# MLP phase: weight loads split into two streams, normalised-token tiles moved between pools, next group prepared one step earlier, first step's PSUM tiles spread over more banks

A Trainium2 kernel in Tile, reviewed for correctness before it was run.

## The reference

~~~python
import numpy as np
import jax
import jax.numpy as jnp
def _softmax(x, axis=-1):
    return jax.nn.softmax(x, axis=axis)
def _gelu(x):
    return jax.nn.gelu(x, approximate=True)
def _silu(x):
    return jax.nn.silu(x)
def _sigmoid(x):
    return jax.nn.sigmoid(x)
def _layernorm(x, axis=-1, eps=1e-05):
    m = jnp.mean(x, axis=axis, keepdims=True)
    v = jnp.var(x, axis=axis, keepdims=True)
    return (x - m) / jnp.sqrt(v + eps)
def _scatter_add(tgt, idx, src, axis=0):
    return tgt.at[idx].add(src)
def _segment_sum(src, seg, n):
    return jax.ops.segment_sum(src, seg, n)
kernel_name = 'mk_xattn_seq_d2_seqx_r4_a7b5fe'
def setup_inputs(seed: int=0):
    np.random.seed(seed)
    _w = jnp.asarray
    def _rec_inputs():
        import jax
        import jax.numpy as jnp
        _rk = jax.random.key(seed)
        x = -0.0002928 + 1 * jax.random.normal(jax.random.fold_in(_rk, 1), (16, 128, 512), jnp.float32)
        _lenS = 128 - jax.random.randint(jax.random.fold_in(_rk, 7), (16,), 0, max(1, 128 // 4) + 1, jnp.int32)
        _lenS2 = 128 - jax.random.randint(jax.random.fold_in(_rk, 8), (16,), 0, max(1, 128 // 4) + 1, jnp.int32)
        _ctx_2048P = jax.random.normal(jax.random.fold_in(_rk, 11), (16, 16, 512), jnp.float32)
        _ctx_2048c = jax.random.dirichlet(jax.random.fold_in(_rk, 511), 0.3 * jnp.ones((16,), jnp.float32), (16, 128))
        _ctx_2048t = jnp.einsum('bsk,bkd->bsd', _ctx_2048c, _ctx_2048P)
        _ctx_2048t = _ctx_2048t * jax.lax.rsqrt(jnp.mean(jnp.square(_ctx_2048t)) + 1e-12) * 0.953939
        ctx_2048 = -1.39393e-06 + 0.999914 * (_ctx_2048t + 0.3 * jax.random.normal(jax.random.fold_in(_rk, 611), (16, 128, 512), jnp.float32))
        _validS = jnp.arange(128)[None, :] < _lenS[:, None]
        _validS2 = jnp.arange(128)[None, :] < _lenS2[:, None]
        _causal = jnp.tril(jnp.ones((128, 128), dtype=bool))
        mask_1x1xSxS2_fc1 = jnp.where(jnp.broadcast_to(_validS2[0:1, None, None, :], (1, 1, 128, 128)), 1.0, 0.0).astype(jnp.float32)
        mask_Bx1xSxS2_ff1 = jnp.where(jnp.ones((16, 1, 128, 128), dtype=bool), 1.0, 0.0).astype(jnp.float32)
        mask_BxS2_bf1 = jnp.ones((16, 128), dtype=bool)
        return (x, ctx_2048, mask_1x1xSxS2_fc1, mask_Bx1xSxS2_ff1, mask_BxS2_bf1)
    x, ctx_2048, mask_1x1xSxS2_fc1, mask_Bx1xSxS2_ff1, mask_BxS2_bf1 = _rec_inputs()
    def _L0_xattn_setup():
        import jax, jax.numpy as jnp
        import numpy as np
        H = 512
        NH = 16
        HD = H // NH
        EPS = 1e-05
        def gelu(x):
            return 0.5 * x * (1.0 + jnp.tanh(0.7978845608028654 * x * (1.0 + 0.044715 * x * x)))
        def layernorm(x, scale, bias):
            m = jnp.mean(x, axis=-1, keepdims=True)
            v = jnp.mean(jnp.square(x - m), axis=-1, keepdims=True)
            return (x - m) * jax.lax.rsqrt(v + EPS) * scale + bias
        def split_heads(x):
            b, s, _ = x.shape
            return x.reshape(b, s, NH, HD).transpose(0, 2, 1, 3)
        def merge_heads(x):
            b, nh, s, hd = x.shape
            return x.transpose(0, 2, 1, 3).reshape(b, s, nh * hd)
        def attention(q, k, v, mask):
            scores = jnp.einsum('bhqd,bhkd->bhqk', q, k) / jnp.sqrt(jnp.float32(HD))
            scores = scores * mask - 10000.0 * (1.0 - mask)
            probs = jax.nn.softmax(scores, axis=-1)
            return jnp.einsum('bhqk,bhkd->bhqd', probs, v)
        key = jax.random.key(seed)
        ks = jax.random.split(key, 16)
        b, s, t = (2, 256, 256)
        w = lambda k, i, o: jax.random.normal(k, (i, o), jnp.float32) * 0.02
        inp = {'hidden_states': jax.random.normal(ks[0], (b, s, H), jnp.float32), 'encoder_states': jax.random.normal(ks[1], (b, t, H), jnp.float32), 'ltor_mask': jnp.tril(jnp.ones((1, 1, s, s), jnp.float32)), 'cross_mask': jnp.ones((b, 1, s, t), jnp.float32), 'ln1_s': jnp.ones((H,), jnp.float32), 'ln1_b': jnp.zeros((H,), jnp.float32), 'w_qkv': w(ks[2], H, 3 * H), 'b_qkv': jnp.zeros((3 * H,), jnp.float32), 'w_ao': w(ks[3], H, H), 'b_ao': jnp.zeros((H,), jnp.float32), 'ln2_s': jnp.ones((H,), jnp.float32), 'ln2_b': jnp.zeros((H,), jnp.float32), 'w_q': w(ks[4], H, H), 'b_q': jnp.zeros((H,), jnp.float32), 'w_kv': w(ks[5], H, 2 * H), 'b_kv': jnp.zeros((2 * H,), jnp.float32), 'w_co': w(ks[6], H, H), 'b_co': jnp.zeros((H,), jnp.float32), 'ln3_s': jnp.ones((H,), jnp.float32), 'ln3_b': jnp.zeros((H,), jnp.float32), 'w1': w(ks[7], H, 4 * H), 'b1': jnp.zeros((4 * H,), jnp.float32), 'w2': w(ks[8], 4 * H, H), 'b2': jnp.zeros((H,), jnp.float32)}
        return inp
    _L0_xattn_all = _L0_xattn_setup()
    _L0_xattn_in = {k: v for k, v in _L0_xattn_all.items() if k in ('ln1_s', 'ln1_b', 'w_qkv', 'b_qkv', 'w_ao', 'b_ao', 'ln2_s', 'ln2_b', 'w_q', 'b_q', 'w_kv', 'b_kv', 'w_co', 'b_co', 'ln3_s', 'ln3_b', 'w1', 'b1', 'w2', 'b2')}
    del _L0_xattn_all
    def _L1_xattn_setup():
        import jax, jax.numpy as jnp
        import numpy as np
        HIDDEN = 512
        HEADS = 16
        HEAD_DIM = HIDDEN // HEADS
        LN_EPS = 1e-05
        GATE_INIT = 0.5
        def _layer_norm(x, gamma, beta):
            mu = jnp.mean(x, axis=-1, keepdims=True)
            var = jnp.mean(jnp.square(x - mu), axis=-1, keepdims=True)
            return (x - mu) * jax.lax.rsqrt(var + LN_EPS) * gamma + beta
        key = jax.random.key(seed)
        ks = jax.random.split(key, 8)
        B, T_TEXT, T_AUDIO = (4, 512, 375)
        s = 0.02
        return {'hidden_states': jax.random.normal(ks[0], (B, T_TEXT, HIDDEN), jnp.float32), 'audio_kv': jax.random.normal(ks[1], (B, T_AUDIO, HIDDEN), jnp.float32), 'audio_attention_mask': jnp.ones((B, T_AUDIO), dtype=bool), 'Wq': jax.random.normal(ks[2], (HIDDEN, HIDDEN), jnp.float32) * s, 'Wk': jax.random.normal(ks[3], (HIDDEN, HIDDEN), jnp.float32) * s, 'Wv': jax.random.normal(ks[4], (HIDDEN, HIDDEN), jnp.float32) * s, 'Wo': jax.random.normal(ks[5], (HIDDEN, HIDDEN), jnp.float32) * s, 'ln_gamma': jnp.ones((HIDDEN,), jnp.float32), 'ln_beta': jnp.zeros((HIDDEN,), jnp.float32), 'gate': jnp.array([GATE_INIT], jnp.float32)}
    _L1_xattn_all = _L1_xattn_setup()
    _L1_xattn_in = {k: v for k, v in _L1_xattn_all.items() if k in ('Wq', 'Wk', 'Wv', 'Wo', 'ln_gamma', 'ln_beta', 'gate')}
    del _L1_xattn_all
    return {'x': x, 'ctx_2048': ctx_2048, 'mask_1x1xSxS2_fc1': mask_1x1xSxS2_fc1, 'mask_Bx1xSxS2_ff1': mask_Bx1xSxS2_ff1, 'mask_BxS2_bf1': mask_BxS2_bf1, 'L0_xattn_ln1_s': _L0_xattn_in['ln1_s'], 'L0_xattn_ln1_b': _L0_xattn_in['ln1_b'], 'L0_xattn_w_qkv': _L0_xattn_in['w_qkv'], 'L0_xattn_b_qkv': _L0_xattn_in['b_qkv'], 'L0_xattn_w_ao': _L0_xattn_in['w_ao'], 'L0_xattn_b_ao': _L0_xattn_in['b_ao'], 'L0_xattn_ln2_s': _L0_xattn_in['ln2_s'], 'L0_xattn_ln2_b': _L0_xattn_in['ln2_b'], 'L0_xattn_w_q': _L0_xattn_in['w_q'], 'L0_xattn_b_q': _L0_xattn_in['b_q'], 'L0_xattn_w_kv': _L0_xattn_in['w_kv'], 'L0_xattn_b_kv': _L0_xattn_in['b_kv'], 'L0_xattn_w_co': _L0_xattn_in['w_co'], 'L0_xattn_b_co': _L0_xattn_in['b_co'], 'L0_xattn_ln3_s': _L0_xattn_in['ln3_s'], 'L0_xattn_ln3_b': _L0_xattn_in['ln3_b'], 'L0_xattn_w1': _L0_xattn_in['w1'], 'L0_xattn_b1': _L0_xattn_in['b1'], 'L0_xattn_w2': _L0_xattn_in['w2'], 'L0_xattn_b2': _L0_xattn_in['b2'], 'L1_xattn_Wq': _L1_xattn_in['Wq'], 'L1_xattn_Wk': _L1_xattn_in['Wk'], 'L1_xattn_Wv': _L1_xattn_in['Wv'], 'L1_xattn_Wo': _L1_xattn_in['Wo'], 'L1_xattn_ln_gamma': _L1_xattn_in['ln_gamma'], 'L1_xattn_ln_beta': _L1_xattn_in['ln_beta'], 'L1_xattn_gate': _L1_xattn_in['gate']}
def reference(x, ctx_2048, mask_1x1xSxS2_fc1, mask_Bx1xSxS2_ff1, mask_BxS2_bf1, L0_xattn_ln1_s, L0_xattn_ln1_b, L0_xattn_w_qkv, L0_xattn_b_qkv, L0_xattn_w_ao, L0_xattn_b_ao, L0_xattn_ln2_s, L0_xattn_ln2_b, L0_xattn_w_q, L0_xattn_b_q, L0_xattn_w_kv, L0_xattn_b_kv, L0_xattn_w_co, L0_xattn_b_co, L0_xattn_ln3_s, L0_xattn_ln3_b, L0_xattn_w1, L0_xattn_b1, L0_xattn_w2, L0_xattn_b2, L1_xattn_Wq, L1_xattn_Wk, L1_xattn_Wv, L1_xattn_Wo, L1_xattn_ln_gamma, L1_xattn_ln_beta, L1_xattn_gate):
    import jax
    import jax.numpy as jnp
    def _L0_xattn_ref(hidden_states, encoder_states, ltor_mask, cross_mask, ln1_s, ln1_b, w_qkv, b_qkv, w_ao, b_ao, ln2_s, ln2_b, w_q, b_q, w_kv, b_kv, w_co, b_co, ln3_s, ln3_b, w1, b1, w2, b2):
        import jax, jax.numpy as jnp
        import numpy as np
        H = 512
        NH = 16
        HD = H // NH
        EPS = 1e-05
        def gelu(x):
            return 0.5 * x * (1.0 + jnp.tanh(0.7978845608028654 * x * (1.0 + 0.044715 * x * x)))
        def layernorm(x, scale, bias):
            m = jnp.mean(x, axis=-1, keepdims=True)
            v = jnp.mean(jnp.square(x - m), axis=-1, keepdims=True)
            return (x - m) * jax.lax.rsqrt(v + EPS) * scale + bias
        def split_heads(x):
            b, s, _ = x.shape
            return x.reshape(b, s, NH, HD).transpose(0, 2, 1, 3)
        def merge_heads(x):
            b, nh, s, hd = x.shape
            return x.transpose(0, 2, 1, 3).reshape(b, s, nh * hd)
        def attention(q, k, v, mask):
            scores = jnp.einsum('bhqd,bhkd->bhqk', q, k) / jnp.sqrt(jnp.float32(HD))
            scores = scores * mask - 10000.0 * (1.0 - mask)
            probs = jax.nn.softmax(scores, axis=-1)
            return jnp.einsum('bhqk,bhkd->bhqd', probs, v)
        ln_out = layernorm(hidden_states, ln1_s, ln1_b)
        qkv = ln_out @ w_qkv + b_qkv
        q, k, v = jnp.split(qkv, 3, axis=-1)
        ctx = merge_heads(attention(split_heads(q), split_heads(k), split_heads(v), ltor_mask))
        attn_out = ctx @ w_ao + b_ao
        x = hidden_states + attn_out
        ln_out = layernorm(x, ln2_s, ln2_b)
        q = ln_out @ w_q + b_q
        kv = encoder_states @ w_kv + b_kv
        k, v = jnp.split(kv, 2, axis=-1)
        ctx = merge_heads(attention(split_heads(q), split_heads(k), split_heads(v), cross_mask))
        cross_out = ctx @ w_co + b_co
        x = x + cross_out
        ln_out = layernorm(x, ln3_s, ln3_b)
        mlp_out = gelu(ln_out @ w1 + b1) @ w2 + b2
        return x + mlp_out
    def _L1_xattn_ref(hidden_states, audio_kv, audio_attention_mask, Wq, Wk, Wv, Wo, ln_gamma, ln_beta, gate):
        import jax, jax.numpy as jnp
        import numpy as np
        HIDDEN = 512
        HEADS = 16
        HEAD_DIM = HIDDEN // HEADS
        LN_EPS = 1e-05
        GATE_INIT = 0.5
        def _layer_norm(x, gamma, beta):
            mu = jnp.mean(x, axis=-1, keepdims=True)
            var = jnp.mean(jnp.square(x - mu), axis=-1, keepdims=True)
            return (x - mu) * jax.lax.rsqrt(var + LN_EPS) * gamma + beta
        B, Tt, D = hidden_states.shape
        Ta = audio_kv.shape[1]
        scale = HEAD_DIM ** (-0.5)
        a = _layer_norm(audio_kv, ln_gamma, ln_beta)
        Q = (hidden_states @ Wq.T).reshape(B, Tt, HEADS, HEAD_DIM).transpose(0, 2, 1, 3)
        K = (a @ Wk.T).reshape(B, Ta, HEADS, HEAD_DIM).transpose(0, 2, 1, 3)
        V = (a @ Wv.T).reshape(B, Ta, HEADS, HEAD_DIM).transpose(0, 2, 1, 3)
        scores = jnp.einsum('bhtd,bhsd->bhts', Q, K) * scale
        mask = audio_attention_mask[:, None, None, :]
        scores = jnp.where(mask, scores, jnp.float32(-jnp.inf))
        attn = jax.nn.softmax(scores, axis=-1)
        out = jnp.einsum('bhts,bhsd->bhtd', attn, V)
        out = out.transpose(0, 2, 1, 3).reshape(B, Tt, D)
        out = out @ Wo.T
        return hidden_states + jnp.tanh(gate) * out
    x = _L0_xattn_ref(x, ctx_2048, mask_1x1xSxS2_fc1, mask_Bx1xSxS2_ff1, L0_xattn_ln1_s, L0_xattn_ln1_b, L0_xattn_w_qkv, L0_xattn_b_qkv, L0_xattn_w_ao, L0_xattn_b_ao, L0_xattn_ln2_s, L0_xattn_ln2_b, L0_xattn_w_q, L0_xattn_b_q, L0_xattn_w_kv, L0_xattn_b_kv, L0_xattn_w_co, L0_xattn_b_co, L0_xattn_ln3_s, L0_xattn_ln3_b, L0_xattn_w1, L0_xattn_b1, L0_xattn_w2, L0_xattn_b2)
    x = _L1_xattn_ref(x, ctx_2048, mask_BxS2_bf1, L1_xattn_Wq, L1_xattn_Wk, L1_xattn_Wv, L1_xattn_Wo, L1_xattn_ln_gamma, L1_xattn_ln_beta, L1_xattn_gate)
    return x
_drawn_inputs = setup_inputs
def setup_inputs(seed=0):
    import zlib
    import numpy as np
    out = dict(_drawn_inputs(seed))
    spreads = {'L0_xattn_ln1_s': (1.0, 0.2),
     'L0_xattn_ln1_b': (0.0, 0.418),
     'L0_xattn_b_qkv': (0.0, 0.1),
     'L0_xattn_b_ao': (0.0, 0.1),
     'L0_xattn_ln2_s': (1.0, 0.6),
     'L0_xattn_ln2_b': (0.0, 2.0),
     'L0_xattn_b_q': (0.0, 2.0),
     'L0_xattn_b_kv': (0.0, 0.1),
     'L0_xattn_b_co': (0.0, 0.1),
     'L0_xattn_ln3_s': (1.0, 0.2),
     'L0_xattn_ln3_b': (0.0, 0.337),
     'L0_xattn_b1': (0.0, 0.1),
     'L0_xattn_b2': (0.0, 0.1),
     'L1_xattn_ln_gamma': (1.0, 0.6),
     'L1_xattn_ln_beta': (0.0, 0.8)}
    factors = {'L0_xattn_w_q': 64.0, 'L1_xattn_Wq': 8.0, 'L1_xattn_Wk': 8.0}
    for name, (base, spread) in spreads.items():
        noise = np.random.default_rng([zlib.crc32(name.encode()), seed]).standard_normal(out[name].shape)
        drawn = base * np.exp(spread * noise) if base else spread * noise
        out[name] = jnp.asarray(drawn.astype(out[name].dtype))
    for name, factor in factors.items():
        out[name] = (out[name] * factor).astype(out[name].dtype)
    return out
~~~

## The kernel before

This version passed the check below.

~~~python
import math
from collections import deque
from contextlib import ExitStack
import concourse.bass as bass
import concourse.tile as tile
from concourse import mybir
from concourse.masks import make_identity
from concourse._compat import with_exitstack
F32 = mybir.dt.float32
U8 = mybir.dt.uint8
AF = mybir.ActivationFunctionType
ALU = mybir.AluOpType
AX = mybir.AxisListType
P = 128
NB = 16
S = 128
H = 512
NH = 16
HD = 32
KC = H // P
GB = 4
NG = NB // GB
TG = GB * S
NF = 4 * H // P
EPS = 1e-5
SCALE = 1.0 / math.sqrt(HD)
MASKED = 1e30
@with_exitstack
def decoder_then_gated_cross_attention(ctx: ExitStack, tc: tile.TileContext, a: dict, out: bass.AP):
    nc = tc.nc
    cpool = ctx.enter_context(tc.tile_pool(name="const", bufs=1))
    wpool = ctx.enter_context(tc.tile_pool(name="weights", bufs=6))
    work = ctx.enter_context(tc.tile_pool(name="work", bufs=1))
    psum = ctx.enter_context(tc.tile_pool(name="psum", bufs=1, space=bass.MemoryType.PSUM))
    flip = [0]
    def ps(tag, name):
        if tag == "mm":
            flip[0] ^= 1
            tag = f"mm{flip[0]}"
        return psum.tile([P, 512], F32, tag=tag, name=name, bufs={"sc": 4, "pt": 2}.get(tag, 1))
    turn = [0]
    def copy_out(dst, src):
        turn[0] += 1
        if turn[0] % 2:
            nc.scalar.copy(dst, src)
        else:
            nc.vector.tensor_copy(dst, src)
    def load_tokens(ap, g, name, tag, pool, bufs=1):
        t = pool.tile([P, GB, H], F32, tag=tag, name=f"{name}{g}", bufs=bufs)
        nc.sync.dma_start(out=t, in_=ap[g * GB : (g + 1) * GB].rearrange("b s d -> s b d"))
        return t
    def load_weight(ap, r0, c0, name):
        t = wpool.tile([P, KC, H], F32, tag="w", name=name)
        nc.sync.dma_start(out=t, in_=ap[r0 : r0 + H, c0 : c0 + H].rearrange("(k p) n -> p k n", p=P))
        return t
    def load_row(ap, name):
        t = work.tile([P, H], F32, tag="row", name=name, bufs=2)
        nc.sync.dma_start(out=t, in_=ap.partition_broadcast(P))
        return t
    ident = cpool.tile([P, P], F32, tag="ident", name="ident")
    make_identity(nc, ident)
    mhalf = cpool.tile([P, GB], F32, tag="mhalf", name="mhalf")
    nc.gpsimd.memset(mhalf, -0.5)
    x = [load_tokens(a["x"], 0, "x", "x0", cpool)]
    vectors = [
        ("ln1_s", a["L0_xattn_ln1_s"]), ("ln1_b", a["L0_xattn_ln1_b"]), ("b_qk", a["L0_xattn_b_qkv"][0 : 2 * H]),
        ("ln2_s", a["L0_xattn_ln2_s"]), ("ln2_b", a["L0_xattn_ln2_b"]), ("b_q", a["L0_xattn_b_q"]),
        ("b_k", a["L0_xattn_b_kv"][0:H]), ("ln3_s", a["L0_xattn_ln3_s"]), ("ln3_b", a["L0_xattn_ln3_b"]),
        ("b1", a["L0_xattn_b1"]), ("gamma", a["L1_xattn_ln_gamma"]), ("beta", a["L1_xattn_ln_beta"]),
    ]
    nrow = sum(ap.shape[0] for _, ap in vectors) // P
    vrows = cpool.tile([nrow, P], F32, tag="vrows", name="vrows")
    at, row = {}, 0
    for name, ap in vectors:
        n = ap.shape[0] // P
        nc.scalar.dma_start(out=vrows[row : row + n, :], in_=ap.rearrange("(c p) -> c p", p=P))
        at[name] = row
        row += n
    vcols = cpool.tile([P, nrow], F32, tag="vcols", name="vcols")
    tv = ps("mm", "tv")
    nc.tensor.transpose(tv[:, 0:nrow], vrows, ident[0:nrow, 0:nrow])
    nc.vector.tensor_copy(vcols, tv[:, 0:nrow])
    def col(name, c):
        i = at[name] + c
        return vcols[:, i : i + 1]
    w = {}
    w["sq"] = load_weight(a["L0_xattn_w_qkv"], 0, 0, "w_sq")
    w["sk"] = load_weight(a["L0_xattn_w_qkv"], 0, H, "w_sk")
    w["sv"] = load_weight(a["L0_xattn_w_qkv"], 0, 2 * H, "w_sv")
    bv_row = load_row(a["L0_xattn_b_qkv"][2 * H : 3 * H], "bv_row")
    bo_row = load_row(a["L0_xattn_b_ao"], "bao_row")
    ms1 = cpool.tile([P, S], F32, tag="ms1", name="ms1")
    ma1 = cpool.tile([P, S], F32, tag="ma1", name="ma1")
    def mask_terms(ms, ma):
        nc.vector.tensor_scalar(ma, ms, 1.0, -10000.0, ALU.subtract, ALU.mult)
        nc.vector.tensor_scalar(ms, ms, -SCALE, None, ALU.mult)
    nc.scalar.dma_start(out=ms1, in_=a["mask_1x1xSxS2_fc1"][0, 0])
    mask_terms(ms1, ma1)
    mrow8 = cpool.tile([NB, S], U8, tag="mrow8", name="mrow8")
    nc.scalar.dma_start(out=mrow8, in_=a["mask_BxS2_bf1"])
    mrow = cpool.tile([NB, S], F32, tag="mrow", name="mrow")
    nc.vector.tensor_copy(mrow, mrow8)
    some = cpool.tile([NB, 1], F32, tag="some", name="some")
    nc.vector.tensor_reduce(some, mrow, AX.X, ALU.max)
    nc.vector.reciprocal(some, some)
    nc.vector.tensor_scalar(mrow, mrow, some, None, ALU.mult)
    tm = ps("mm", "tm")
    nc.tensor.transpose(tm[:, 0:NB], mrow, ident[0:NB, 0:NB])
    mcol = cpool.tile([P, NB], F32, tag="mcol", name="mcol")
    nc.vector.tensor_copy(mcol, tm[:, 0:NB])
    gate = cpool.tile([P, 1], F32, tag="gate", name="gate")
    nc.scalar.dma_start(out=gate, in_=a["L1_xattn_gate"].partition_broadcast(P))
    nc.scalar.activation(gate, gate, AF.Tanh)
    w["so"] = load_weight(a["L0_xattn_w_ao"], 0, 0, "w_ao")
    for g in range(1, NG):
        x.append(load_tokens(a["x"], g, "x", f"x{g}", cpool))
    def load_enc(g):
        return load_tokens(a["ctx_2048"], g, "enc", "enc", work, bufs=2)
    def normalize(src, dst, name, batches=range(GB)):
        for b in batches:
            mv = work.tile([P, 2], F32, tag="mv", name=f"mv_{name}_{b}", bufs=4)
            st = work.tile([P, 6], F32, tag="st", name=f"st_{name}_{b}", bufs=4)
            nc.vector.bn_stats(st, src[:, b, :])
            nc.vector.bn_aggr(mv, st)
            rstd = work.tile([P, 1], F32, tag="rstd", name=f"rstd_{name}_{b}", bufs=4)
            nc.vector.tensor_scalar(rstd, mv[:, 1:2], EPS, None, ALU.add)
            nc.gpsimd.tensor_tensor(rstd, rstd, mhalf[:, 0:1], ALU.pow)
            nc.vector.tensor_scalar(dst[:, b, :], src[:, b, :], mv[:, 0:1], rstd, ALU.subtract, ALU.mult)
    def ln_tile(name):
        return work.tile([P, GB, H], F32, tag="ln", name=f"ln_{name}")
    def act_tile(name):
        return work.tile([P, KC, TG], F32, tag="actT", name=f"T_{name}")
    def transpose_chunk(t, src, k, name, scale=None, bias=None):
        tp = ps("mm", f"tp_{name}_{k}")
        for b in range(GB):
            nc.tensor.transpose(tp[:, b * S : (b + 1) * S], src[:, b, k * P : (k + 1) * P], ident)
        if scale is None:
            copy_out(t[:, k, :], tp)
        else:
            nc.scalar.activation(t[:, k, :], tp, AF.Identity, bias=col(bias, k), scale=col(scale, k))
    def project_chunk(t, wt, actT, c, name, bias=None, bias0=0):
        mm = ps("mm", f"mm_{name}_{c}")
        for k in range(KC):
            nc.tensor.matmul(mm, wt[:, k, c * P : (c + 1) * P], actT[:, k, :], start=(k == 0), stop=(k == KC - 1))
        if bias is None:
            copy_out(t[:, c, :], mm)
        else:
            nc.scalar.activation(t[:, c, :], mm, AF.Identity, bias=col(bias, bias0 + c))
    def values_chunk(v, wt, actT, b, name, bias_row=None, keep=None):
        mm = ps("mm", f"mm_{name}_{b}")
        for k in range(KC):
            nc.tensor.matmul(mm, actT[:, k, b * S : (b + 1) * S], wt[:, k, :], start=(k == 0), stop=(k == KC - 1))
        if keep is None:
            nc.vector.tensor_tensor(v[:, b, :], mm, bias_row, ALU.add)
        else:
            nc.vector.tensor_scalar(v[:, b, :], mm, keep[:, b : b + 1], None, ALU.mult)
    def qkv_tiles(sec):
        sec.q = work.tile([P, KC, TG], F32, tag="qT", name=f"q_{sec.name}", bufs=2)
        sec.k = work.tile([P, KC, TG], F32, tag="kT", name=f"k_{sec.name}", bufs=2)
        sec.v = work.tile([P, GB, H], F32, tag="v", name=f"v_{sec.name}", bufs=2)
    class Section:
        pass
    class Batch:
        def __init__(self, sec, b):
            self.sec, self.b, self.name = sec, b, f"{sec.name}_{b}"
            self.sc, self.s, self.mn, self.sum, self.pT = {}, {}, {}, {}, {}
    def scores(bt):
        sec, t = bt.sec, slice(bt.b * S, (bt.b + 1) * S)
        for j in range(GB):
            bt.sc[j] = ps("sc", f"sc_{bt.name}_{j}")
        for c in range(KC):
            for j in range(GB):
                r = slice(j * HD, (j + 1) * HD)
                nc.tensor.matmul(
                    bt.sc[j][:, c * S : (c + 1) * S], sec.q[r, c, t], sec.k[r, c, t], start=True, stop=True
                )
    def scale_unit(bt, j):
        s = work.tile([P, KC, S], F32, tag="s", name=f"s_{bt.name}_{j}", bufs=6)
        bt.s[j] = s
        bt.sec.scale_mask(s, bt.sc.pop(j).rearrange("p (c k) -> p c k", k=S), bt.b)
    def exp_unit(bt, j):
        s = bt.s[j]
        mn = work.tile([P, KC], F32, tag="mn", name=f"mn_{bt.name}_{j}", bufs=4)
        sm = work.tile([P, KC], F32, tag="sum", name=f"sum_{bt.name}_{j}", bufs=4)
        nc.vector.tensor_reduce(mn, s, AX.X, ALU.min)
        for c in range(KC):
            nc.scalar.activation(
                s[:, c, :], s[:, c, :], AF.Exp, bias=mn[:, c : c + 1], scale=-1.0, accum_out=sm[:, c : c + 1]
            )
        bt.sum[j] = sm
    def norm_unit(bt, j):
        s, sm = bt.s[j], bt.sum.pop(j)
        nc.vector.reciprocal(sm, sm)
        nc.gpsimd.tensor_tensor(s, s, sm.unsqueeze(2).to_broadcast([P, KC, S]), ALU.mult)
    def turn_unit(bt, j):
        s = bt.s.pop(j)
        tp = ps("pt", f"pt_{bt.name}_{j}")
        for c in range(KC):
            nc.tensor.transpose(tp[:, c * S : (c + 1) * S], s[:, c, :], ident)
        pT = work.tile([P, KC, S], F32, tag="pT", name=f"pT_{bt.name}_{j}", bufs=6)
        copy_out(pT.rearrange("p c q -> p (c q)"), tp)
        bt.pT[j] = pT
    def mix(bt):
        sec, b = bt.sec, bt.b
        av = ps("mm", f"av_{bt.name}")
        for c in range(KC):
            for j in range(GB):
                h = c * GB + j
                nc.tensor.matmul(
                    av[j * HD : (j + 1) * HD, c * S : (c + 1) * S], sec.v[:, b, h * HD : (h + 1) * HD],
                    bt.pT[j][:, c, :], start=True, stop=True,
                )
        mT = work.tile([P, KC, S], F32, tag="mT", name=f"mT_{bt.name}", bufs=2)
        copy_out(mT.rearrange("p c q -> p (c q)"), av)
        bt.mT = mT
    def out_project(bt):
        mm = ps("mm", f"mo_{bt.name}")
        for c in range(KC):
            nc.tensor.matmul(mm, bt.mT[:, c, :], bt.sec.w_o[:, c, :], start=(c == 0), stop=(c == KC - 1))
        bt.sec.finish(mm, bt.b)
    def attend(sections, prepared):
        jobs = deque()
        def fill(n):
            for _ in range(min(n, len(jobs))):
                jobs.popleft()()
        if not prepared:
            sections[0].normalize(range(GB))
            jobs.extend(sections[0].jobs())
            fill(len(jobs))
        scored, turned, mixed = deque(), deque(), deque()
        if len(sections) > 1:
            sections[1].normalize(range(GB))
        for i, sec in enumerate(sections):
            if i + 1 < len(sections):
                jobs.extend(sections[i + 1].jobs())
            total, done = len(jobs), 0
            for b in range(GB):
                bt = Batch(sec, b)
                for m in range(GB):
                    step = b * GB + m
                    if m == 0:
                        scores(bt)
                    if m < 2:
                        scale_unit(bt, 2 * m)
                        scale_unit(bt, 2 * m + 1)
                    sec.add_mask(bt.s[m], b)
                    want = total * (step + 1) // (GB * GB)
                    fill(want - done)
                    done = want
                    if scored:
                        norm_unit(*scored[-1])
                    exp_unit(bt, m)
                    scored.append((bt, m))
                    if len(scored) > 2:
                        turn_unit(*scored.popleft())
                    if m == 2 and turned:
                        mix(turned[0])
                    if m == 3 and turned:
                        out_project(turned.popleft())
                turned.append(bt)
                if b == GB - 1 and i + 2 < len(sections):
                    sections[i + 2].normalize(range(GB))
        norm_unit(*scored[-1])
        while scored:
            turn_unit(*scored.popleft())
        while turned:
            mix(turned[0])
            out_project(turned.popleft())
    def bcast_rows(ap):
        return ap.unsqueeze(1).to_broadcast([P, KC, S])
    def residual(g):
        def finish(mm, b):
            nc.vector.tensor_tensor(x[g][:, b, :], x[g][:, b, :], mm, ALU.add)
        return finish
    def add_row(g, row_):
        for b in range(GB):
            nc.gpsimd.tensor_tensor(x[g][:, b, :], x[g][:, b, :], row_, ALU.add)
    class SelfAttention(Section):
        def __init__(self, g):
            self.g, self.name = g, f"A{g}"
            self.finish = residual(g)
        def normalize(self, batches):
            self.ln = ln_tile(self.name)
            normalize(x[self.g], self.ln, self.name, batches)
            add_row(self.g, bo_row)
        def jobs(self):
            n, ln = self.name, self.ln
            lnT = act_tile(n)
            qkv_tiles(self)
            self.w_o = w["so"]
            out = [lambda k=k: transpose_chunk(lnT, ln, k, n, "ln1_s", "ln1_b") for k in range(KC)]
            out += [lambda c=c: project_chunk(self.q, w["sq"], lnT, c, f"q_{n}", "b_qk", 0) for c in range(KC)]
            out += [lambda c=c: project_chunk(self.k, w["sk"], lnT, c, f"k_{n}", "b_qk", KC) for c in range(KC)]
            out += [lambda b=b: values_chunk(self.v, w["sv"], lnT, b, f"v_{n}", bv_row) for b in range(GB)]
            return out
        def scale_mask(self, s, sc, b):
            nc.vector.tensor_tensor(s, sc, bcast_rows(ms1), ALU.mult)
        def add_mask(self, s, b):
            nc.gpsimd.tensor_tensor(s, s, bcast_rows(ma1), ALU.add)
    class CrossAttention(Section):
        def __init__(self, g):
            self.g, self.name = g, f"B{g}"
            self.finish = residual(g)
        def normalize(self, batches):
            if self.g == 0:
                w["ck"] = load_weight(a["L0_xattn_w_kv"], 0, 0, "w_ck")
                w["cv"] = load_weight(a["L0_xattn_w_kv"], 0, H, "w_cv")
                w["bcv"] = load_row(a["L0_xattn_b_kv"][H : 2 * H], "bcv_row")
                w["bco"] = load_row(a["L0_xattn_b_co"], "bco_row")
            self.enc = load_enc(self.g)
            self.ln = ln_tile(self.name)
            normalize(x[self.g], self.ln, self.name, batches)
            add_row(self.g, w["bco"])
        def jobs(self):
            g, n, ln = self.g, self.name, self.ln
            if g == 0:
                w["cq"] = load_weight(a["L0_xattn_w_q"], 0, 0, "w_cq")
                w["co"] = load_weight(a["L0_xattn_w_co"], 0, 0, "w_co")
            self.ms = work.tile([P, GB, S], F32, tag="ms", name=f"ms_{g}", bufs=2)
            self.ma = work.tile([P, GB, S], F32, tag="ma", name=f"ma_{g}", bufs=2)
            nc.sync.dma_start(
                out=self.ms, in_=a["mask_Bx1xSxS2_ff1"][g * GB : (g + 1) * GB, 0].rearrange("b q k -> q b k")
            )
            mask_terms(self.ms, self.ma)
            encT = act_tile(f"e{g}")
            lnT = []
            qkv_tiles(self)
            self.w_o = w["co"]
            def turn_ln(k):
                if k == 0:
                    lnT.append(act_tile(n))
                transpose_chunk(lnT[0], ln, k, n, "ln2_s", "ln2_b")
            out = [lambda k=k: transpose_chunk(encT, self.enc, k, f"e{g}") for k in range(KC)]
            out += [lambda c=c: project_chunk(self.k, w["ck"], encT, c, f"k_{n}", "b_k", 0) for c in range(KC)]
            out += [lambda b=b: values_chunk(self.v, w["cv"], encT, b, f"v_{n}", w["bcv"]) for b in range(GB)]
            out += [lambda k=k: turn_ln(k) for k in range(KC)]
            out += [lambda c=c: project_chunk(self.q, w["cq"], lnT[0], c, f"q_{n}", "b_q", 0) for c in range(KC)]
            return out
        def scale_mask(self, s, sc, b):
            nc.vector.tensor_tensor(s, sc, bcast_rows(self.ms[:, b, :]), ALU.mult)
        def add_mask(self, s, b):
            nc.gpsimd.tensor_tensor(s, s, bcast_rows(self.ma[:, b, :]), ALU.add)
    HF = TG // 2
    def halves(t):
        return [[t[:, 2 * i : 2 * i + 2, j * HF : (j + 1) * HF] for j in range(2)] for i in range(2)]
    def quarter(pool, tag, name, bufs):
        return pool.tile([P, 2, HF], F32, tag=tag, name=name, bufs=bufs)
    def weight_sums(wt, t, eng):
        (b11, b12), (b21, b22) = halves(wt)
        t2, t3, t4 = (t[:, n] for n in range(3))
        eng.tensor_tensor(t3, b22, b12, ALU.subtract)
        eng.tensor_tensor(b12, b12, b11, ALU.subtract)
        eng.tensor_tensor(t2, b22, b12, ALU.subtract)
        eng.tensor_tensor(t4, t2, b21, ALU.subtract)
        return [b11, b21, b22, t4, b12, t2, t3]
    def token_sums(xt, s3, s2, s4, eng):
        (x11, x21), (x12, x22) = halves(xt)
        eng.tensor_tensor(s3, x11, x21, ALU.subtract)
        eng.tensor_tensor(x21, x21, x22, ALU.add)
        eng.tensor_tensor(s2, x21, x11, ALU.subtract)
        eng.tensor_tensor(s4, x12, s2, ALU.subtract)
        return [x11, x12, s4, x22, x21, s2, s3]
    NI = 4
    steps = [(g, i) for g in range(NG) for i in range(NI)]
    def mlp(after_last):
        b2_row = load_row(a["L0_xattn_b2"], "b2_row")
        db1 = cpool.tile([P, NF], F32, tag="db1", name="db1")
        for i in range(NI):
            c0 = at["b1"] + i * KC
            nc.vector.tensor_tensor(
                db1[:, 2 * i : 2 * i + 2], vcols[:, c0 + 2 : c0 + 4], vcols[:, c0 : c0 + 2], ALU.subtract
            )
        def prepare(g):
            ln = ln_tile(f"C{g}")
            normalize(x[g], ln, f"C{g}")
            add_row(g, b2_row)
            return ln
        def turn(g, ln):
            t = wpool.tile([P, KC, TG], F32, tag="w", name=f"T_C{g}")
            for k in range(KC):
                transpose_chunk(t, ln, k, f"C{g}", "ln3_s", "ln3_b")
            s3, s2, s4 = (quarter(work, "pT", f"sx{n}_{g}", 6) for n in range(3))
            return token_sums(t, s3, s2, s4, nc.gpsimd)
        def load(n):
            g, i = steps[n]
            w1 = load_weight(a["L0_xattn_w1"], 0, i * H, f"w1_{g}_{i}")
            w2 = load_weight(a["L0_xattn_w2"], i * H, 0, f"w2_{g}_{i}")
            t1 = work.tile([P, 3, 2, HF], F32, tag="v", name=f"t1_{n}", bufs=2)
            t2 = work.tile([P, 3, 2, HF], F32, tag="enc", name=f"t2_{n}", bufs=2)
            return weight_sums(w1, t1, nc.vector), weight_sums(w2, t2, nc.vector)
        def hidden_product(n, p, left, right, h):
            g, i = steps[n]
            mm = psum.tile([P, 512], F32, tag="mm0", name=f"h_{n}_{p}", bufs=1)
            for o in range(2):
                for k in range(2):
                    nc.tensor.matmul(
                        mm[:, o * HF : (o + 1) * HF], right[:, k, o * P : (o + 1) * P], left[:, k, :],
                        start=(k == 0), stop=(k == 1),
                    )
            mm = mm.rearrange("p (o t) -> p o t", t=HF)
            (h11, h21), (h12, h22) = halves(h)
            def gelu(block):
                nc.scalar.activation(block, block, AF.Gelu_apprx_tanh)
            if p == 0:
                for o in range(2):
                    nc.scalar.activation(h11[:, o], mm[:, o], AF.Identity, bias=col("b1", i * KC + o))
            elif p == 5:
                nc.vector.tensor_tensor(h12, mm, h11, ALU.add)
            elif p == 1:
                nc.vector.tensor_tensor(h11, mm, h11, ALU.add)
                gelu(h11)
            elif p == 6:
                nc.vector.tensor_tensor(h21, mm, h12, ALU.add)
            elif p == 4:
                for o in range(2):
                    nc.scalar.activation(
                        h22[:, o], mm[:, o], AF.Identity, bias=db1[:, 2 * i + o : 2 * i + o + 1]
                    )
                nc.gpsimd.tensor_tensor(h12, h12, h22, ALU.add)
                nc.gpsimd.tensor_tensor(h22, h22, h21, ALU.add)
                gelu(h22)
            elif p == 3:
                nc.vector.tensor_tensor(h21, h21, mm, ALU.subtract)
                gelu(h21)
            elif p == 2:
                nc.vector.tensor_tensor(h12, mm, h12, ALU.add)
                gelu(h12)
        def out_product(n, p, left, right, acc):
            g, i = steps[n]
            if i == 0:
                tag, bufs = ("sc", 4) if p < 4 else ("pt", 2) if p < 6 else ("mm1", 1)
                acc[p] = psum.tile([P, 512], F32, tag=tag, name=f"o_{g}_{p}", bufs=bufs)
            for b in range(2):
                for k in range(2):
                    nc.tensor.matmul(
                        acc[p][:, b * HF : (b + 1) * HF], left[:, k, b * P : (b + 1) * P], right[:, k, :],
                        start=(i == 0 and b == 0 and k == 0), stop=(i == NI - 1 and k == 1), skip_group_check=True,
                    )
            if i < NI - 1:
                return
            mm = acc[p].rearrange("p (b n) -> p b n", n=HF)
            (x11, x12), (x21, x22) = halves(x[g])
            add, gadd = nc.vector.tensor_tensor, nc.gpsimd.tensor_tensor
            if p == 0:
                acc["m1"] = quarter(work, "s", f"m1_{g}", 6)
                nc.scalar.copy(acc["m1"], mm)
                gadd(x11, x11, acc["m1"], ALU.add)
            elif p == 1:
                add(x11, mm, x11, ALU.add)
            elif p == 3:
                add(x21, x21, mm, ALU.subtract)
            elif p == 5:
                acc["u2"] = quarter(work, "s", f"u2_{g}", 6)
                add(acc["u2"], mm, acc["m1"], ALU.add)
                gadd(x12, x12, acc["u2"], ALU.add)
            elif p == 6:
                acc["u3"] = quarter(work, "s", f"u3_{g}", 6)
                add(acc["u3"], mm, acc["u2"], ALU.add)
                gadd(x21, x21, acc["u3"], ALU.add)
                gadd(x22, x22, acc["u3"], ALU.add)
            elif p == 4:
                m5 = quarter(work, "s", f"m5_{g}", 6)
                nc.scalar.copy(m5, mm)
                gadd(x12, x12, m5, ALU.add)
                gadd(x22, x22, m5, ALU.add)
            elif p == 2:
                add(x12, mm, x12, ALU.add)
        H_ORDER = (0, 5, 1, 6, 4, 3, 2)
        O_ORDER = (0, 1, 3, 5, 6, 4, 2)
        sides = turn(0, prepare(0))
        weights = {0: load(0)}
        before = None
        acc = {}
        for n in range(len(steps) + 1):
            if n + 1 < len(steps):
                weights[n + 1] = load(n + 1)
            if n < len(steps):
                g, i = steps[n]
                if i == 0 and n:
                    sides = following
                h = work.tile([P, KC, TG], F32, tag="qT", name=f"h_{n}", bufs=2)
                if i == 1 and g + 1 < NG:
                    ln = prepare(g + 1)
            for r in range(7):
                if n < len(steps):
                    p = H_ORDER[r]
                    hidden_product(n, p, sides[p], weights[n][0][p], h)
                if before is not None:
                    p = O_ORDER[r]
                    out_product(n - 1, p, before[p], weights[n - 1][1][p], acc)
            if n < len(steps):
                t = work.tile([P, 3, 2, HF], F32, tag="kT", name=f"sh_{n}", bufs=2)
                before = token_sums(h, t[:, 0], t[:, 1], t[:, 2], nc.gpsimd)
                if i == 2 and g + 1 < NG:
                    following = turn(g + 1, ln)
            if n == len(steps) - 1:
                after_last()
            weights.pop(n - 1, None)
    def load_gated_weight(key, ap):
        raw = load_weight(ap, 0, 0, f"raw_{key}")
        t = wpool.tile([P, KC, H], F32, tag="w", name=f"gw_{key}")
        for k in range(KC):
            tp = ps("mm", f"tw_{key}_{k}")
            for c in range(KC):
                nc.tensor.transpose(tp[:, c * P : (c + 1) * P], raw[:, c, k * P : (k + 1) * P], ident)
            copy_out(t[:, k, :], tp)
        w[f"g{key}"] = t
    class GatedAttention(Section):
        def __init__(self, g):
            self.g, self.name = g, f"D{g}"
        def normalize(self, batches):
            self.enc = load_enc(self.g)
            normalize(self.enc, self.enc, self.name, batches)
        def jobs(self):
            g, n = self.g, self.name
            m8 = work.tile([P, GB, S], U8, tag="m8", name=f"m8_{g}", bufs=2)
            nc.sync.dma_start(
                out=m8.rearrange("p b k -> p (b k)"),
                in_=a["mask_BxS2_bf1"][g * GB : (g + 1) * GB].rearrange("b k -> (b k)").partition_broadcast(P),
            )
            self.ma = work.tile([P, GB, S], F32, tag="ma", name=f"gma_{g}", bufs=2)
            nc.vector.tensor_scalar(self.ma, m8, 1.0, -MASKED, ALU.subtract, ALU.mult)
            aT = act_tile(f"a{g}")
            xT = []
            qkv_tiles(self)
            self.w_o = w["go"]
            keep = mcol[:, g * GB : (g + 1) * GB]
            def turn_x(k):
                if k == 0:
                    xT.append(act_tile(n))
                transpose_chunk(xT[0], x[g], k, n)
            out = [lambda k=k: transpose_chunk(aT, self.enc, k, f"a{g}", "gamma", "beta") for k in range(KC)]
            out += [lambda c=c: project_chunk(self.k, w["gk"], aT, c, f"k_{n}") for c in range(KC)]
            out += [lambda b=b: values_chunk(self.v, w["gv"], aT, b, f"v_{n}", keep=keep) for b in range(GB)]
            out += [lambda k=k: turn_x(k) for k in range(KC)]
            out += [lambda c=c: project_chunk(self.q, w["gq"], xT[0], c, f"q_{n}") for c in range(KC)]
            return out
        def scale_mask(self, s, sc, b):
            nc.vector.scalar_tensor_tensor(s, sc, -SCALE, bcast_rows(self.ma[:, b, :]), ALU.mult, ALU.add)
        def add_mask(self, s, b):
            pass
        def finish(self, mm, b):
            xb = x[self.g][:, b, :]
            nc.vector.scalar_tensor_tensor(xb, mm, gate, xb, ALU.mult, ALU.add)
            nc.sync.dma_start(out=out[self.g * GB + b], in_=xb)
    def prepare_gated():
        load_gated_weight("k", a["L1_xattn_Wk"])
    attend([SelfAttention(g) for g in range(NG)] + [CrossAttention(g) for g in range(NG)], False)
    mlp(prepare_gated)
    load_gated_weight("v", a["L1_xattn_Wv"])
    load_gated_weight("q", a["L1_xattn_Wq"])
    load_gated_weight("o", a["L1_xattn_Wo"])
    attend([GatedAttention(g) for g in range(NG)], False)
_INS = [
    "x", "ctx_2048", "mask_1x1xSxS2_fc1", "mask_Bx1xSxS2_ff1", "mask_BxS2_bf1",
    "L0_xattn_ln1_s", "L0_xattn_ln1_b", "L0_xattn_w_qkv", "L0_xattn_b_qkv", "L0_xattn_w_ao", "L0_xattn_b_ao",
    "L0_xattn_ln2_s", "L0_xattn_ln2_b", "L0_xattn_w_q", "L0_xattn_b_q", "L0_xattn_w_kv", "L0_xattn_b_kv",
    "L0_xattn_w_co", "L0_xattn_b_co", "L0_xattn_ln3_s", "L0_xattn_ln3_b", "L0_xattn_w1", "L0_xattn_b1",
    "L0_xattn_w2", "L0_xattn_b2", "L1_xattn_Wq", "L1_xattn_Wk", "L1_xattn_Wv", "L1_xattn_Wo",
    "L1_xattn_ln_gamma", "L1_xattn_ln_beta", "L1_xattn_gate",
]
def kernel(**inputs):
    import numpy as _np
    import concourse.bacc as _bacc
    from concourse.bass_utils import run_bass_kernel_spmd as _run
    nc = _bacc.Bacc("TRN2", target_bir_lowering=False, num_devices=1)
    arrays, args = {}, {}
    for name in _INS:
        arr = _np.ascontiguousarray(inputs[name])
        arrays[f"in_{name}_dram"] = arr
        args[name] = nc.dram_tensor(
            f"in_{name}_dram", arr.shape, mybir.dt.from_np(arr.dtype), kind="ExternalInput"
        ).ap()
    out = nc.dram_tensor("out_0_dram", (NB, S, H), F32, kind="ExternalOutput").ap()
    with tile.TileContext(nc) as tc:
        decoder_then_gated_cross_attention(tc, args, out)
    r = _run(nc, [arrays], core_ids=[0])
    return r.results[0]["out_0_dram"]
~~~

## The change

The MLP runs Strassen-Winograd block products over sixteen steps, and this version eases the pressure on the six weight slots. The first-layer weights are still fetched one step ahead, while the second-layer weights are fetched in the step before their use, and token tiles of even groups move to the idle `actT` slot. Normalising and transposing the next group both start one step earlier. The first step has no output products beside it, so its hidden products rotate over three PSUM tags to overlap evacuation with matmuls.

~~~diff
--- before.py
+++ after.py
@@ -375,23 +375,25 @@
             normalize(x[g], ln, f"C{g}")
             add_row(g, b2_row)
             return ln
         def turn(g, ln):
-            t = wpool.tile([P, KC, TG], F32, tag="w", name=f"T_C{g}")
+            t = wpool.tile([P, KC, TG], F32, tag="w", name=f"T_C{g}") if g % 2 else act_tile(f"C{g}")
             for k in range(KC):
                 transpose_chunk(t, ln, k, f"C{g}", "ln3_s", "ln3_b")
             s3, s2, s4 = (quarter(work, "pT", f"sx{n}_{g}", 6) for n in range(3))
             return token_sums(t, s3, s2, s4, nc.gpsimd)
-        def load(n):
+        def load_w1(n):
             g, i = steps[n]
-            w1 = load_weight(a["L0_xattn_w1"], 0, i * H, f"w1_{g}_{i}")
-            w2 = load_weight(a["L0_xattn_w2"], i * H, 0, f"w2_{g}_{i}")
-            t1 = work.tile([P, 3, 2, HF], F32, tag="v", name=f"t1_{n}", bufs=2)
-            t2 = work.tile([P, 3, 2, HF], F32, tag="enc", name=f"t2_{n}", bufs=2)
-            return weight_sums(w1, t1, nc.vector), weight_sums(w2, t2, nc.vector)
+            wt = load_weight(a["L0_xattn_w1"], 0, i * H, f"w1_{g}_{i}")
+            return weight_sums(wt, work.tile([P, 3, 2, HF], F32, tag="v", name=f"t1_{n}", bufs=2), nc.vector)
+        def load_w2(n):
+            g, i = steps[n]
+            wt = load_weight(a["L0_xattn_w2"], i * H, 0, f"w2_{g}_{i}")
+            return weight_sums(wt, work.tile([P, 3, 2, HF], F32, tag="enc", name=f"t2_{n}", bufs=2), nc.vector)
         def hidden_product(n, p, left, right, h):
             g, i = steps[n]
-            mm = psum.tile([P, 512], F32, tag="mm0", name=f"h_{n}_{p}", bufs=1)
+            tag = ("mm0", "mm1", "pt")[H_ORDER.index(p) % 3] if n == 0 else "mm0"
+            mm = psum.tile([P, 512], F32, tag=tag, name=f"h_{n}_{p}", bufs=2 if tag == "pt" else 1)
             for o in range(2):
                 for k in range(2):
                     nc.tensor.matmul(
                         mm[:, o * HF : (o + 1) * HF], right[:, k, o * P : (o + 1) * P], left[:, k, :],
@@ -467,36 +469,37 @@
                 add(x12, mm, x12, ALU.add)
         H_ORDER = (0, 5, 1, 6, 4, 3, 2)
         O_ORDER = (0, 1, 3, 5, 6, 4, 2)
         sides = turn(0, prepare(0))
-        weights = {0: load(0)}
+        right1, right2 = {0: load_w1(0)}, {}
         before = None
         acc = {}
         for n in range(len(steps) + 1):
+            if n < len(steps):
+                right2[n] = load_w2(n)
             if n + 1 < len(steps):
-                weights[n + 1] = load(n + 1)
+                right1[n + 1] = load_w1(n + 1)
             if n < len(steps):
                 g, i = steps[n]
                 if i == 0 and n:
                     sides = following
                 h = work.tile([P, KC, TG], F32, tag="qT", name=f"h_{n}", bufs=2)
-                if i == 1 and g + 1 < NG:
+                if i == 0 and g + 1 < NG:
                     ln = prepare(g + 1)
             for r in range(7):
                 if n < len(steps):
                     p = H_ORDER[r]
-                    hidden_product(n, p, sides[p], weights[n][0][p], h)
+                    hidden_product(n, p, sides[p], right1[n][p], h)
                 if before is not None:
                     p = O_ORDER[r]
-                    out_product(n - 1, p, before[p], weights[n - 1][1][p], acc)
+                    out_product(n - 1, p, before[p], right2[n - 1][p], acc)
             if n < len(steps):
                 t = work.tile([P, 3, 2, HF], F32, tag="kT", name=f"sh_{n}", bufs=2)
                 before = token_sums(h, t[:, 0], t[:, 1], t[:, 2], nc.gpsimd)
-                if i == 2 and g + 1 < NG:
+                if i == 1 and g + 1 < NG:
                     following = turn(g + 1, ln)
             if n == len(steps) - 1:
                 after_last()
-            weights.pop(n - 1, None)
     def load_gated_weight(key, ap):
         raw = load_weight(ap, 0, 0, f"raw_{key}")
         t = wpool.tile([P, KC, H], F32, tag="w", name=f"gw_{key}")
         for k in range(KC):
~~~

## The check

The check is the build for the chip, then a run in the instruction-level simulator with its race detector on. The run must end, and the outputs must be finite and agree with the reference within bounds. The ways it can end:

A. it passes
B. a data race: two accesses to the same memory (SBUF, PSUM or DRAM) that nothing orders, a PSUM bank conflict among them
C. a semaphore race: a wait that different increments can meet, or an increment or clear that is not ordered with a wait and can change what the wait sees
D. deadlock or hang: instructions wait on each other for ever, whether the build finds the cycle, the simulator stops, or the run times out
E. NaN or inf turns up in an output or on the way
F. wrong values: finite, but they differ from the reference by more than the check allows
G. a read of memory that was never written or still holds another tile's data, or an access out of bounds
H. the build refuses the kernel: no space, an operand or instruction that the hardware rules do not allow, or a check of the builder such as low-precision accumulation
I. the chip stops the program with an error

## The review, before the run

**Weight slots (`w`, six).** The order of first writes is now w1_0, w2_0, w1_1, w2_1, w1_2, T_C1, w2_2, w1_3 and so on. In iteration n the live tiles are w1_n, w2_{n-1}, w2_n, w1_{n+1} and at most one odd `T_C`, so five of six. T_C1 is last read by `hidden_product` at n=7 and T_C3 is written from n=9, so they never overlap. At n=15 w1 has no successor, which leaves room for `raw_k` and `gw_k`.

**`actT` (one slot).** T_C0 is last read at n=3 and T_C2 is first written after n=5's products. T_C2 is last read at n=11, before the gated section's `a0`. Safe.

**Scratch tags.**
- `v` and `enc` have two slots each. t1_{n+1} needs hidden n-1 finished, and t2_n needs out n-2 finished. Both come earlier in the code.
- `pT` has six slots and holds three sums for each of two groups. The third group comes after the first is done.
- `ln` has one slot. `prepare(g + 1)` at n=4g waits for the transposes of `turn(g)`. Those wait at most for out 4g-1, which needs nothing from the new `ln`.

**PSUM.** The tags total 4+2+1+1 = 8 banks, as before. At n=0 the hidden tiles use mm0, mm1, pt, mm0, mm1, pt, mm0. All are evacuated before out 0 claims `pt` and `mm1` for its accumulators. `bufs` stays 2 for `pt` and 1 for the others. Each half of a hidden product is complete before the next `start=True`. The output groups keep a single `start` per bank, as before.

**Indices.** `right1[n]` is filled at n-1, or before the loop for 0. `right2[n - 1]` is filled in iteration n-1, the last being 15 for n=16. `ln` is set at i==0 and used at i==1. `following` is ready before n=4, 8 and 12. `H_ORDER` is bound before the first call. Dropping `weights.pop` is harmless, because slots are released by accessors, as the never-popped `w` dictionary already shows.

**Data order.** `normalize` reads `x[g+1]` before `add_row`, and output products for that group come a step-group later. The arithmetic is unchanged.

**Least trusted place: `turn` at i==1 against `mm1`.** Before the MLP there are 2+64+80+64 = 210 `ps("mm")` calls, so every `turn` starts on `mm1`: chunks 0 and 2 on `mm1`, chunks 1 and 3 on `mm0`. `acc[6]` holds `mm1` from out 4g until out 4g+3, so chunks 0 and 2 of `turn(g+1)` wait that long.

T_C1 now precedes w2_2 in the `w` order, where formerly w2_3 was already ahead of it. Suppose T_C1's place in the order were claimed only by chunk 0's activation. Then w2_2 would wait for it, out 2 and out 3 would wait for w2_2, and `mm1` would never free.

The earlier version bears on this. There, chunk 1 on `mm0` had to be evacuated into T_C1 before the h_3 tiles could use `mm0`, while chunk 0 was still stuck behind `acc[6]`. That build passed, so a later chunk can obtain the slot without chunk 0. The chunk writes are disjoint (`t[:, k, :]`), so they do not order each other.

By the same rule chunk 1 gives T_C1 its slot here, w2_2 follows, and out 3 frees `mm1`. One risk remains: the tag order might be tied to the code's first write instruction rather than to the tile.

The late chunks still finish before hidden 4g+4, and no output product needs them. The `mm1` tiles of `after_last` also wait for out 15, as they did before.

Chances: A 0.66, B 0.02, C 0.01, D 0.25, E 0.01, F 0.02, G 0.01, H 0.02, I 0.00.

Forecast: A

## The result

The version deadlocked.

~~~text
DeadlockException: Deadlock detected!
Tile gma_2_8086 (needed by I-8087, InstTensorScalarPtr from kernel.py::525) is waiting for a slot of tag 'ma' of pool 'work' (bufs=2); all of that tag's slots are held by gma_0_7330, gma_1_7493.
Tile mv_C3_0_6263 (needed by I-6266, InstBNStatsAggregate from kernel.py::124) is waiting for a slot of tag 'mv' of pool 'work' (bufs=4); all of that tag's slots are held by mv_C2_0_5778, mv_C2_1_5786, mv_C2_2_5794, mv_C2_3_5802.
Tile ln_C2_5777 (needed by I-5785, InstTensorScalarPtr from kernel.py::128) is waiting for a slot of tag 'ln' of pool 'work' (bufs=1); all of that tag's slots are held by ln_C1_5337.
Tile tp_C1_0_5535 (needed by I-5536, InstMatmult from kernel.py::136) is waiting for a slot of tag 'mm1' of pool 'psum' (bufs=1); all of that tag's slots are held by o_0_6_5500.
If the tiles on a line above must be live at the same time, raise bufs= for their tag or give some of them another tag.
  line 578, in kernel: with tile.TileContext(nc) as tc:
~~~

## The repair

A later version passed the same check. Against the failing version:

~~~diff
--- before.py
+++ after.py
@@ -130,8 +130,8 @@
         return work.tile([P, GB, H], F32, tag="ln", name=f"ln_{name}")
     def act_tile(name):
         return work.tile([P, KC, TG], F32, tag="actT", name=f"T_{name}")
-    def transpose_chunk(t, src, k, name, scale=None, bias=None):
-        tp = ps("mm", f"tp_{name}_{k}")
+    def transpose_chunk(t, src, k, name, scale=None, bias=None, bank="mm"):
+        tp = ps(bank, f"tp_{name}_{k}")
         for b in range(GB):
             nc.tensor.transpose(tp[:, b * S : (b + 1) * S], src[:, b, k * P : (k + 1) * P], ident)
         if scale is None:
@@ -375,10 +375,11 @@
             normalize(x[g], ln, f"C{g}")
             add_row(g, b2_row)
             return ln
-        def turn(g, ln):
-            t = wpool.tile([P, KC, TG], F32, tag="w", name=f"T_C{g}") if g % 2 else act_tile(f"C{g}")
-            for k in range(KC):
-                transpose_chunk(t, ln, k, f"C{g}", "ln3_s", "ln3_b")
+        def turned_tile(g):
+            return wpool.tile([P, KC, TG], F32, tag="w", name=f"T_C{g}") if g % 2 else act_tile(f"C{g}")
+        def turn(g, t, ln, k):
+            transpose_chunk(t, ln, k, f"C{g}", "ln3_s", "ln3_b", "mm0" if g else "mm")
+        def sums_of(g, t):
             s3, s2, s4 = (quarter(work, "pT", f"sx{n}_{g}", 6) for n in range(3))
             return token_sums(t, s3, s2, s4, nc.gpsimd)
         def load_w1(n):
@@ -469,7 +470,11 @@
                 add(x12, mm, x12, ALU.add)
         H_ORDER = (0, 5, 1, 6, 4, 3, 2)
         O_ORDER = (0, 1, 3, 5, 6, 4, 2)
-        sides = turn(0, prepare(0))
+        ln = prepare(0)
+        lnT = turned_tile(0)
+        for k in range(KC):
+            turn(0, lnT, ln, k)
+        sides = sums_of(0, lnT)
         right1, right2 = {0: load_w1(0)}, {}
         before = None
         acc = {}
@@ -483,8 +488,9 @@
                 if i == 0 and n:
                     sides = following
                 h = work.tile([P, KC, TG], F32, tag="qT", name=f"h_{n}", bufs=2)
-                if i == 0 and g + 1 < NG:
+                if i == 1 and g + 1 < NG:
                     ln = prepare(g + 1)
+                lnT = turned_tile(g + 1) if i == 2 and g + 1 < NG else None
             for r in range(7):
                 if n < len(steps):
                     p = H_ORDER[r]
@@ -492,11 +498,13 @@
                 if before is not None:
                     p = O_ORDER[r]
                     out_product(n - 1, p, before[p], right2[n - 1][p], acc)
+                if n < len(steps) and lnT is not None and r < KC:
+                    turn(g + 1, lnT, ln, r)
             if n < len(steps):
                 t = work.tile([P, 3, 2, HF], F32, tag="kT", name=f"sh_{n}", bufs=2)
                 before = token_sums(h, t[:, 0], t[:, 1], t[:, 2], nc.gpsimd)
-                if i == 1 and g + 1 < NG:
-                    following = turn(g + 1, ln)
+                if lnT is not None:
+                    following = sums_of(g + 1, lnT)
             if n == len(steps) - 1:
                 after_last()
     def load_gated_weight(key, ap):
~~~

## Which parts matter

Each of these was run through the same check:

- only the part of the repair at lines 133 to 134 (from `def transpose_chunk(t, src, k, name, scale=None, bias=None):`) of the failing version: deadlocked, as before
- the repair without its part at lines 486 to 488 (from `if i == 0 and g + 1 < NG:`) of the failing version: gave wrong values ("output 0 (16, 128, 512): relative error 4.144e-01 (under 2e-2 is asked for); farthest at (10, 15, 415): -3.495577573776245 for -0.6053963303565979")
- the repair without its part at lines 495 to 495 (from `if n < len(steps):`) of the failing version: read memory that it had not written, or went out of bounds ("RuntimeError: Attempt to read data for sbuf tensor T_C1_5549 (id: 780) accessed memory that's potentially conflicting with /   - w1_0_1_5329 (line 53, id: 752)")

## Why

**The fault.** `transpose_chunk` takes its PSUM tile from `ps("mm", ...)`, which alternates `mm1` and `mm0`. For group 1, chunk 0 falls on `mm1`, as the message says. `mm1` has one slot and also serves as an accumulator: `("mm1", 1)` for p = 6.

**Order in the code, group 0.**
1. Trip n=1, inside the `r` loop: `o_0_6` takes `mm1`. It is released only after out product 3, which stands in trip n=4.
2. End of trip n=1 (`if i == 1 and g + 1 < NG:`): `turn(1, ln)`. Its code-first write of `T_C1` (tag `w`) is chunk 0's activation, fed by `tp_C1_0`.
3. Trip n=2: `right2[n] = load_w2(n)` and `load_w1(n + 1)` make `w2_0_2` and `w1_0_3`. Trip n=3 makes `w2_0_3`. All three follow `T_C1` in tag `w`.

`tp_C1_0` waits for `o_0_6`, the message's last line. `o_0_6` waits for out product 3, which needs those three weights. They wait for their turn behind `T_C1`, whose code-first write waits for `tp_C1_0`. The ring is closed.

That third link is inferred, not printed. It fits the report. A load needs only a slot, yet no `w` line appears, as expected if the loads wait on order and not on a full tag. No `mm0` line appears either, so chunks 1 and 3 had apparently been evacuated. Hidden product 2, whose `w1_0_2` stands ahead of `T_C1`, could then use `mm0`; the `mm0` tiles after it, of hidden product 3, lack `w1_0_3`.

The other lines follow from this.
- `ln_C1` (n=0) keeps `ln_C2` (n=4) waiting, because chunk 0 has not read it.
- The `mv_C2` tiles keep `mv_C3_0` (n=8) waiting.
- `gma_0` and `gma_1` keep `gma_2` waiting in the gated phase.

Out product 3 consumes none of these.

**Why the earlier version built.** There `load(3)` stood at the start of n=2 and `turn(1)` at its end. All weights up to step 3 preceded `T_C1`, and out product 3 needed nothing behind it. By this account, either the later `w2` load or the earlier `turn` alone would close the ring (not run).

**The repair.** By this account the decisive expression is `"mm0" if g else "mm"`. Chunk 0 of group 1 no longer asks for the accumulator's bank, so the ring opens. That is a cure.

Moving the turn to i == 2 and into the `r` loop puts `w2_0_2` and `w1_0_3` ahead of `T_C1`, but `w2_0_3` stays behind it. By this account it would not suffice on `mm1` (not run).

**The partial runs.**
- Lines 133 to 134 alone deadlocked. The default `bank="mm"` changes nothing until a caller passes another bank.
- Without lines 486 to 488, `lnT` stays at `turned_tile(0)`. Each of the sixteen steps then overwrites `T_C0`, hence wrong values. It did not deadlock with `prepare` still at i == 0, so the early `prepare` does not by itself cause the deadlock. This run also took away both `mm1` and the `w` tile, so it does not isolate the bank.
- Without line 495, `T_C1` is never filled by `turn`; its first reader in the code is `token_sums`, and the message ties the bytes read to `w1_0_1`.

Off the ring, and kept by the repair: the three-tag rotation at n == 0, `act_tile` for even groups, and the dropped `weights.pop`.

**Not settled.** No run changed only the bank at the call in `turn`; that is the smallest repair this account suggests (not run). How Tile ties tag order to a tile with several writers is inferred from the report and the two passing versions.

## On a chip

No program reaches a chip: the message comes from closing `with tile.TileContext(nc) as tc:`, so the build stops first. The ring combines a real one-bank wait on `mm1` with Tile's order of first writes in `w`; nothing shown says what a chip would do with it.

## The review in hindsight

The review found the ring, gave D 0.25, and then closed the suspicion wrongly. It wrote that if the place of `T_C1` were claimed only by chunk 0's activation, `w2_2` would wait and "`mm1` would never free". It even named the remaining risk: "the tag order might be tied to the code's first write instruction rather than to the tile."

The step that failed is "By the same rule chunk 1 gives T_C1 its slot here, w2_2 follows". The passing version supports only the first half. It shows that chunk 1 can write `T_C1` while chunk 0 is stuck. It does not show that later tiles of tag `w` may then pass.

Listing tag `w` in the old code would have shown this. Behind `T_C1` came the weights of step 4 and later, the later `T_C` tiles and the gated weights, none of which out product 3 needs. The old pass was therefore silent on the very point relied upon. In the new code `w2_0_2`, `w1_0_3` and `w2_0_3` all stand behind `T_C1`, and out product 3 needs each of them.

The counts of live slots, the PSUM bank totals and the parity that put chunk 0 on `mm1` were right.

## What to carry to other kernels

When loads or producers move relative to each other, list the first writes of each tag in code order and ask whether anything that must finish before a tile's first write stands behind that tile. Free slots do not answer this: here no `w` tile was reported as waiting for one. A temporary that follows a long-lived accumulator in a one-slot PSUM tag waits until the accumulator is released, so check what else waits for that temporary and whether a tag that is freed sooner can serve it. A passing earlier version vouches only for the orderings it actually exercised.
